# A change to a kernel

A Trainium2 kernel in Tile. Each change is traced through the code before it is run; then its result is given, and at the end why.

## The inputs

The reference program's inputs, by name, type and shape:

~~~text
L0_attn_x: float32 [16, 256, 128]
L0_attn_Wq: float32 [128, 128]
L0_attn_bq: float32 [128]
L0_attn_Wk: float32 [128, 32]
L0_attn_bk: float32 [32]
L0_attn_Wv: float32 [128, 32]
L0_attn_bv: float32 [32]
L0_attn_Wo: float32 [128, 128]
L0_attn_bo: float32 [128]
L0_ffn_gate_w: float32 [8, 128]
L0_ffn_experts_gate_up: float32 [8, 352, 128]
L0_ffn_experts_down: float32 [8, 128, 176]
L0_ffn_shared_gate_w: float32 [352, 128]
L0_ffn_shared_up_w: float32 [352, 128]
L0_ffn_shared_down_w: float32 [128, 352]
L0_ffn_shared_expert_gate_w: float32 [1, 128]
L1_attn_W_DQ: float32 [128, 32]
L1_attn_b_DQ: float32 [32]
L1_attn_W_UQ: float32 [32, 1024]
L1_attn_b_UQ: float32 [1024]
L1_attn_W_DKV: float32 [128, 32]
L1_attn_b_DKV: float32 [32]
L1_attn_W_UK: float32 [32, 1024]
L1_attn_b_UK: float32 [1024]
L1_attn_W_UV: float32 [32, 1024]
L1_attn_b_UV: float32 [1024]
L1_attn_W_QR: float32 [32, 256]
L1_attn_b_QR: float32 [256]
L1_attn_W_KR: float32 [128, 32]
L1_attn_b_KR: float32 [32]
L1_attn_W_O: float32 [1024, 128]
L1_attn_b_O: float32 [128]
L1_ffn_W1: float32 [128, 32]
L1_ffn_b1: float32 [32]
L1_ffn_W2: float32 [32, 8]
L1_ffn_b2: float32 [8]
L1_ffn_Wa: float32 [8, 128, 512]
L1_ffn_Wb: float32 [8, 512, 128]
~~~

## The kernel

This version passes the check below.

~~~python
import math
from contextlib import ExitStack
import concourse.bass as bass
import concourse.tile as tile
from concourse import mybir
from concourse.bass import ds, ts
from concourse.masks import make_identity
from concourse._compat import with_exitstack
F32 = mybir.dt.float32
I32 = mybir.dt.int32
AF = mybir.ActivationFunctionType
ALU = mybir.AluOpType
AX = mybir.AxisListType
PSUM = bass.MemoryType.PSUM
P = 128
D = 128
SEQ = 256
TB = 512
NB = TB // SEQ
NTT = TB // P
NST = SEQ // P
EPS = 1e-5
E0, I0, SI0, K0 = 8, 176, 352, 2
R0 = E0 * I0 + SI0
NK0 = (R0 + P - 1) // P
H0, G0, J0, HD0 = 16, 4, 4, 8
SCALE0 = HD0 ** 0.5
H1, DK1, DR1, DC1 = 8, 128, 32, 32
NQ1 = DC1 + DR1
SCALE1 = 1.0 / math.sqrt(DK1 + DR1)
Z1, FF1, RH1, K1 = 8, 512, 32, 3
NF1 = FF1 // P
@with_exitstack
def macaron_kernel(ctx: ExitStack, tc: tile.TileContext, a: dict, out: bass.AP):
    nc = tc.nc
    x = a["x"]
    NT = x.shape[0]
    NBLK = NT // TB
    cpool = ctx.enter_context(tc.tile_pool(name="const", bufs=1))
    small = ctx.enter_context(tc.tile_pool(name="small", bufs=3))
    pre = ctx.enter_context(tc.tile_pool(name="pre", bufs=2))
    wpool = ctx.enter_context(tc.tile_pool(name="zonew", bufs=9))
    psa = ctx.enter_context(tc.tile_pool(name="psa", bufs=2, space=PSUM))
    psb = ctx.enter_context(tc.tile_pool(name="psb", bufs=4, space=PSUM))
    def pa(shape):
        return psa.tile(shape, F32, tag="pa", name="pa")
    def pb(shape):
        return psb.tile(shape, F32, tag="pb", name="pb")
    xs = []
    for t in range(NBLK):
        xt = cpool.tile([P, NTT, D], F32, tag=f"x{t}", name=f"x{t}")
        nc.sync.dma_start(xt, x[ts(t, TB), :].rearrange("(i p) f -> p i f", p=P))
        xs.append(xt)
    def load(name, shape=None, start=0):
        src = a[name]
        t = cpool.tile(list(shape or src.shape), F32, tag=name, name=name)
        nc.gpsimd.dma_start(t[start : start + src.shape[0]], src)
        return t
    def load_rows(name):
        src = a[name]
        t = cpool.tile([P, src.shape[0]], F32, tag=name, name=name)
        nc.gpsimd.dma_start(t, src.partition_broadcast(P))
        return t
    ident = cpool.tile([P, P], F32, tag="ident", name="ident")
    make_identity(nc, ident)
    below = cpool.tile([P, E0, E0], F32, tag="below", name="below")
    nc.vector.memset(below, 0.0)
    for i in range(1, E0):
        nc.vector.memset(below[:, i, 0:i], 1.0)
    w_rt = load("w_rt")
    w_gu = cpool.tile([P, 2 * R0], F32, tag="w_gu", name="w_gu")
    for p in range(E0 // 2 + 1):
        cols = slice(p * 4 * I0, (p + 1) * 4 * I0)
        nc.gpsimd.dma_start(w_gu[:, cols], a["w_gu"][:, cols])
    w_dn = load("w_dn")
    w_q0, w_k0, w_v0, w_o0 = load("w_q0"), load("w_k0"), load("w_v0"), load("w_o0")
    b_q0, b_k0 = load("b_q0"), load("b_k0")
    b_v0, b_o0 = load_rows("b_v0"), load_rows("b_o0")
    w_r1, b_r1, w_r2, b_r2 = load("w_r1"), load("b_r1"), load("w_r2"), load_rows("b_r2")
    iota8 = cpool.tile([P, K1, Z1], F32, tag="iota8", name="iota8")
    ranks = cpool.tile([P, K1, Z1], F32, tag="ranks", name="ranks")
    for e in range(Z1):
        nc.vector.memset(iota8[:, :, e], float(e))
    for k in range(K1):
        nc.vector.memset(ranks[:, k, :], float(k))
    w_dq, b_dq = load("w_dq"), load("b_dq")
    w_dk, b_dk, b_dv = load("w_dk"), load("b_dk"), load_rows("b_dv")
    mq = cpool.tile([P, 2, NQ1 + 2], F32, tag="mq", name="mq")
    nc.vector.memset(mq[:, :, NQ1 + 1 : NQ1 + 2], 0.0)
    nc.gpsimd.dma_start(mq[:, :, DC1 : 2 * DC1], a["w_qr"])
    b_mq = cpool.tile([NQ1 + 2, H1], F32, tag="b_mq", name="b_mq")
    nc.vector.memset(b_mq[NQ1 : NQ1 + 2], 0.0)
    nc.gpsimd.dma_start(b_mq[DC1 : 2 * DC1], a["b_qr"])
    w_vo = cpool.tile([P, 2, D], F32, tag="w_vo", name="w_vo")
    b_vo = cpool.tile([P, D], F32, tag="b_vo", name="b_vo")
    ones = cpool.tile([P, DC1], F32, tag="ones", name="ones")
    nc.gpsimd.memset(ones, 1.0)
    def mla_weights(once):
        def load1(name):
            t = once.tile(list(a[name].shape), F32, tag=name, name=name)
            nc.gpsimd.dma_start(t, a[name])
            return t
        w_uq, w_uk, w_uv = load1("w_uq"), load1("w_uk"), load1("w_uv")
        b_uv, w_o1 = load1("b_uv"), load1("w_o1")
        b_o1 = once.tile([P, D], F32, tag="b_o1", name="b_o1")
        nc.gpsimd.dma_start(b_o1, a["b_o1"].partition_broadcast(P))
        b_uvx = once.tile([P, H1, P], F32, tag="b_uvx", name="b_uvx")
        pm = pb([P, 2, DC1 + 1])
        for h in range(H1):
            nc.tensor.matmul(
                pm[ts(h % 4, DC1), h // 4, :],
                w_uq[:, h, 0:DC1],
                w_uk[:, h, :],
                start=True,
                stop=True,
            )
        nc.vector.tensor_copy(mq[:, :, 0:DC1], pm[:, :, 0:DC1])
        nc.vector.tensor_copy(mq[:, :, NQ1 : NQ1 + 1], pm[:, :, DC1 : DC1 + 1])
        pm = pb([DC1 + 1, H1])
        for h in range(H1):
            nc.tensor.matmul(
                pm[:, h : h + 1],
                w_uk[:, h, :],
                w_uq[:, h, DC1 : DC1 + 1],
                start=True,
                stop=True,
            )
        nc.vector.tensor_copy(b_mq[0:DC1], pm[0:DC1])
        nc.vector.tensor_copy(b_mq[NQ1 : NQ1 + 1], pm[DC1 : DC1 + 1])
        pw = pb([P, 2, D])
        for h in range(H1):
            c, e = divmod(h, 2)
            nc.tensor.matmul(
                pw[ts(c, DC1), e, :], w_uv[:, h, :], w_o1[:, h, :], start=True, stop=True
            )
        nc.vector.tensor_copy(w_vo, pw)
        nc.vector.tensor_copy(b_uvx, b_uv.unsqueeze(2).to_broadcast([P, H1, P]))
        pv = pb([P, D])
        for h in range(H1):
            nc.tensor.matmul(
                pv, b_uvx[:, h, :], w_o1[:, h, :], start=(h == 0), stop=(h == H1 - 1)
            )
        nc.vector.tensor_tensor(b_vo, pv, b_o1, ALU.add)
    def transpose4(src, dst):
        pt = pb([P, NTT, P])
        for i in range(NTT):
            nc.tensor.transpose(pt[:, i, :], src[:, i, :], ident)
        nc.vector.tensor_copy(dst, pt.rearrange("p i f -> p (i f)"))
    def layernorm(t):
        xt = xs[t]
        st = small.tile([P, NTT, 6], F32, name="ln_st")
        mv = small.tile([P, NTT, 2], F32, name="ln_mv")
        for i in range(NTT):
            nc.vector.bn_stats(st[:, i, :], xt[:, i, :])
            nc.vector.bn_aggr(mv[:, i, :], st[:, i, :])
        var = small.tile([P, NTT], F32, name="ln_var")
        nc.vector.tensor_scalar(var, mv[:, :, 1], EPS, None, ALU.add)
        sd = small.tile([P, NTT], F32, name="ln_sd")
        nc.scalar.activation(sd, var, AF.Sqrt)
        y = small.tile([P, NTT], F32, name="ln_y")
        nc.vector.reciprocal(y, sd)
        z = small.tile([P, NTT], F32, name="ln_z")
        nc.vector.tensor_tensor(z, y, y, ALU.mult)
        nc.vector.tensor_tensor(z, z, var, ALU.mult)
        nc.vector.tensor_scalar(z, z, -0.5, 1.5, ALU.mult, ALU.add)
        nc.vector.tensor_tensor(y, y, z, ALU.mult)
        xn = pre.tile([P, NTT, D], F32, name="xn")
        for i in range(NTT):
            nc.vector.tensor_scalar(
                xn[:, i, :], xt[:, i, :], mv[:, i, 0:1], y[:, i : i + 1], ALU.subtract, ALU.mult
            )
        xnT = pre.tile([P, TB], F32, name="xnT")
        transpose4(xn, xnT)
        return xnT
    def softmax(dst, logits, n):
        shape = [P, n, E0]
        m = small.tile([P, n], F32, name="sm_m")
        nc.vector.tensor_reduce(m, logits, AX.X, ALU.max)
        ex = small.tile(shape, F32, name="sm_e")
        nc.vector.tensor_tensor(ex, logits, m.unsqueeze(2).to_broadcast(shape), ALU.subtract)
        nc.scalar.activation(ex, ex, AF.Exp)
        s = small.tile([P, n], F32, name="sm_s")
        nc.vector.tensor_reduce(s, ex, AX.X, ALU.add)
        nc.vector.reciprocal(s, s)
        nc.vector.tensor_tensor(dst, ex, s.unsqueeze(2).to_broadcast(shape), ALU.mult)
    def rank_of(s, n):
        shape = [P, n, E0, E0]
        s_j = s.unsqueeze(2).to_broadcast(shape)
        s_i = s.unsqueeze(3).to_broadcast(shape)
        eq = small.tile(shape, F32, name="kt_eq")
        nc.vector.tensor_tensor(eq, s_j, s_i, ALU.is_equal)
        nc.vector.tensor_tensor(eq, eq, below.unsqueeze(1).to_broadcast(shape), ALU.mult)
        gt = small.tile(shape, F32, name="kt_gt")
        nc.vector.tensor_tensor(gt, s_j, s_i, ALU.is_gt)
        nc.vector.tensor_tensor(gt, gt, eq, ALU.add)
        rank = small.tile([P, n, E0], F32, name="kt_rank")
        nc.vector.tensor_reduce(rank, gt, AX.X, ALU.add)
        return rank
    def keep_top(dst, s, n, k):
        rank = rank_of(s, n)
        nc.vector.tensor_scalar(rank, rank, float(k), None, ALU.is_lt)
        nc.vector.tensor_tensor(dst, rank, s, ALU.mult)
    def add_half(t, yT):
        py = pb([P, NTT, D])
        for i in range(NTT):
            nc.tensor.transpose(py[:, i, :], yT[:, ts(i, P)], ident)
        nc.vector.scalar_tensor_tensor(
            xs[t].rearrange("p i f -> p (i f)"),
            py.rearrange("p i f -> p (i f)"),
            0.5,
            xs[t].rearrange("p i f -> p (i f)"),
            ALU.mult,
            ALU.add,
        )
    def tick(seqs, phases, n):
        for phase, lag in phases:
            if 0 <= n - lag < len(seqs):
                phase(seqs[n - lag])
    def moe_pre(t):
        xnT = layernorm(t)
        lg = pb([P, NTT, E0 + 1])
        for i in range(NTT):
            nc.tensor.matmul(lg[:, i, :], xnT[:, ts(i, P)], w_rt, start=True, stop=True)
        sc = small.tile([P, NTT, E0], F32, name="moe_sc")
        softmax(sc, lg[:, :, 0:E0], NTT)
        w = small.tile([P, NTT, E0], F32, name="moe_w")
        keep_top(w, sc, NTT, K0)
        ws = small.tile([P, NTT], F32, name="moe_ws")
        nc.vector.tensor_copy(ws, lg[:, :, E0])
        nc.scalar.activation(ws, ws, AF.Exp, scale=-1.0)
        nc.vector.tensor_scalar(ws, ws, 1.0, None, ALU.add)
        nc.vector.reciprocal(ws, ws)
        return xnT, w, ws
    def moe(pool, t, xnT, w, ws):
        hT = pool.tile([P, NK0, TB], F32, name="hT", bufs=2)
        def up(i):
            h = pool.tile([P, R0], F32, name="h", bufs=2)
            lhsT = xnT[:, ts(i, P)]
            for p in range(E0 // 2 + 1):
                ps = pa([P, 2, TB])
                for c in range(2):
                    nc.tensor.matmul(
                        ps[:, c, 0 : 2 * I0],
                        lhsT,
                        w_gu[:, ts(2 * p + c, 2 * I0)],
                        start=True,
                        stop=True,
                    )
                sg = pool.tile([P, 2, I0], F32, name="sg", bufs=3)
                if p < E0 // 2:
                    nc.scalar.activation(sg, ps[:, :, 0:I0], AF.Silu)
                    for c in range(2):
                        e = 2 * p + c
                        nc.vector.scalar_tensor_tensor(
                            h[:, ts(e, I0)],
                            sg[:, c, :],
                            w[:, i, e : e + 1],
                            ps[:, c, I0 : 2 * I0],
                            ALU.mult,
                            ALU.mult,
                        )
                else:
                    sgf = sg.rearrange("p c f -> p (c f)")
                    nc.scalar.activation(sgf, ps[:, 0, 0:SI0], AF.Silu)
                    nc.vector.scalar_tensor_tensor(
                        h[:, E0 * I0 : R0],
                        sgf,
                        ws[:, i : i + 1],
                        ps[:, 1, 0:SI0],
                        ALU.mult,
                        ALU.mult,
                    )
            return h
        def turn(i, h):
            for k0 in range(0, NK0, 4):
                ks = range(k0, min(k0 + 4, NK0))
                pt = pb([P, 4, P])
                for k in ks:
                    n = min(P, R0 - k * P)
                    nc.tensor.transpose(pt[0:n, k - k0, :], h[:, k * P : k * P + n], ident)
                whole = [k for k in ks if (k + 1) * P <= R0]
                dst = hT[:, k0 : k0 + len(whole), ts(i, P)]
                copy = nc.vector.tensor_copy if (k0 // 4) % 2 == 0 else nc.scalar.copy
                copy(dst, pt[:, 0 : len(whole), :])
                for k in ks:
                    if k not in whole:
                        n = R0 - k * P
                        copy(hT[0:n, k, ts(i, P)], pt[0:n, k - k0, :])
        last = None
        for i in range(NTT):
            h = up(i)
            if last is not None:
                turn(*last)
            last = (i, h)
        turn(*last)
        py = pb([P, TB])
        for k in range(NK0):
            n = min(P, R0 - k * P)
            nc.tensor.matmul(
                py, w_dn[0:n, k, :], hT[0:n, k, :], start=(k == 0), stop=(k == NK0 - 1)
            )
        yT = pool.tile([P, TB], F32, name="yT", bufs=2)
        nc.scalar.copy(yT, py)
        add_half(t, yT)
    def gqa_pre(t):
        return (layernorm(t),)
    def gqa(pool, t, xnT):
        xt = xs[t]
        nc.gpsimd.tensor_tensor(
            xt, xt, b_o0.unsqueeze(1).to_broadcast([P, NTT, D]), ALU.add
        )
        qT = pool.tile([P, TB], F32, name="qT", bufs=2)
        pq = pb([P, TB])
        nc.tensor.matmul(pq, w_q0, xnT, start=True, stop=True)
        nc.vector.tensor_scalar(qT, pq, b_q0, 1.0 / SCALE0, ALU.add, ALU.mult)
        kT = pool.tile([P, J0, TB], F32, name="kT", bufs=2)
        for j0 in range(0, J0, 2):
            pk = pa([P, 2, TB])
            for j in range(2):
                nc.tensor.matmul(pk[:, j, :], w_k0[:, j0 + j, :], xnT, start=True, stop=True)
            for j in range(2):
                nc.scalar.activation(
                    kT[:, j0 + j, :], pk[:, j, :], AF.Identity, bias=b_k0[:, j0 + j : j0 + j + 1]
                )
        v = pool.tile([P, NTT, TB], F32, name="v", bufs=2)
        for i in range(NTT):
            pv = pb([P, TB])
            nc.tensor.matmul(pv, xnT[:, ts(i, P)], w_v0, start=True, stop=True)
            nc.vector.tensor_tensor(v[:, i, :], pv, b_v0, ALU.add)
        def weights(b, g, sums):
            rows = slice(32 * g, 32 * g + 32)
            pr = []
            for st in range(NST):
                sc = pa([P, J0, SEQ])
                for j0 in range(0, J0, 2):
                    nc.tensor.matmul(
                        sc[:, j0 : j0 + 2, :],
                        qT[rows, ts(b * NST + st, P)],
                        kT[rows, j0 : j0 + 2, ts(b, SEQ)],
                        start=True,
                        stop=True,
                    )
                nm = small.tile([P, J0], F32, name="nm0", bufs=4)
                nc.vector.tensor_reduce(nm, sc, AX.X, ALU.max, negate=True)
                p = pool.tile([P, J0, SEQ], F32, name="p", bufs=4)
                for j in range(J0):
                    h = g * J0 + j
                    nc.scalar.activation(
                        p[:, j, :],
                        sc[:, j, :],
                        AF.Exp,
                        bias=nm[:, j : j + 1],
                        accum_out=sums[:, st, h : h + 1],
                    )
                pr.append(p)
            return pr
        def values(b, g, pr, po):
            rows = slice(32 * g, 32 * g + 32)
            pT = pool.tile([P, J0 * NST, SEQ], F32, name="pT", bufs=2)
            for st in range(NST):
                for half in range(2):
                    pt = pb([P, 2, NST, P])
                    for j in range(2):
                        for s in range(NST):
                            nc.tensor.transpose(
                                pt[:, j, s, :], pr[st][:, 2 * half + j, ts(s, P)], ident
                            )
                    dst = pT[:, ts(half, 4), ts(st, P)]
                    src = pt.rearrange("p j s q -> p (j s) q")
                    if half == 0:
                        nc.vector.tensor_copy(dst, src)
                    else:
                        nc.scalar.copy(dst, src)
            for n in range(J0 * NST):
                j, s = divmod(n, NST)
                nc.tensor.matmul(
                    po[rows, :],
                    v[:, b * NST + s, g * P + j * 32 : g * P + j * 32 + 32],
                    pT[:, n, :],
                    start=(n == 0),
                    stop=(n == J0 * NST - 1),
                )
        def finish(b, sums, po):
            rs = small.tile([P, NST, H0], F32, name="rs0")
            nc.vector.reciprocal(rs, sums)
            rx = small.tile([P, NST, H0, HD0], F32, name="rx0")
            nc.vector.tensor_copy(rx, rs.unsqueeze(3).to_broadcast([P, NST, H0, HD0]))
            pr = pb([P, NST, P])
            for st in range(NST):
                nc.tensor.transpose(
                    pr[:, st, :], rx[:, st].rearrange("p h d -> p (h d)"), ident
                )
            rT = pool.tile([P, SEQ], F32, name="rT", bufs=2)
            nc.scalar.copy(rT, pr.rearrange("p s q -> p (s q)"))
            oT = pool.tile([P, SEQ], F32, name="oT", bufs=2)
            nc.vector.tensor_tensor(oT, po, rT, ALU.mult)
            py = pb([P, NST, D])
            for st in range(NST):
                nc.tensor.matmul(py[:, st, :], oT[:, ts(st, P)], w_o0, start=True, stop=True)
            dst = xt[:, ts(b, NST), :]
            nc.vector.tensor_tensor(dst, dst, py, ALU.add)
        for b in range(NB):
            sums = small.tile([P, NST, H0], F32, name="sums0")
            po = pb([P, SEQ])
            last = None
            for g in range(G0):
                pr = weights(b, g, sums)
                if last is not None:
                    values(b, *last, po)
                last = (g, pr)
            values(b, *last, po)
            finish(b, sums, po)
    def zones_pre(t):
        xnT = layernorm(t)
        pooled = small.tile([P, NB], F32, name="pooled")
        nc.vector.tensor_reduce(
            pooled, xnT.rearrange("p (b s) -> p b s", b=NB), AX.X, ALU.add
        )
        ph = pb([RH1, NB])
        nc.tensor.matmul(ph, w_r1, pooled, start=True, stop=True)
        hr = small.tile([RH1, NB], F32, name="hr")
        nc.scalar.activation(hr, ph, AF.Tanh, bias=b_r1, scale=1.0 / SEQ)
        hx = small.tile([RH1, NB, P], F32, name="hx")
        nc.vector.tensor_copy(hx, hr.unsqueeze(2).to_broadcast([RH1, NB, P]))
        pl = pb([P, NB, Z1])
        for b in range(NB):
            nc.tensor.matmul(pl[:, b, :], hx[:, b, :], w_r2, start=True, stop=True)
        lg = small.tile([P, NB, Z1], F32, name="zone_lg")
        nc.vector.tensor_tensor(
            lg, pl, b_r2.unsqueeze(1).to_broadcast([P, NB, Z1]), ALU.add
        )
        sc = small.tile([P, NB, Z1], F32, name="zone_sc")
        softmax(sc, lg, NB)
        rank = rank_of(sc, NB)
        w = small.tile([P, NB, K1], F32, name="zone_w")
        zi = small.tile([P, NB, K1], F32, name="zone_zi")
        shape = [P, K1, Z1]
        for b in range(NB):
            eq = small.tile(shape, F32, name="zone_eq")
            nc.vector.tensor_tensor(
                eq, rank[:, b, :].unsqueeze(1).to_broadcast(shape), ranks, ALU.is_equal
            )
            pick = small.tile(shape, F32, name="zone_pick")
            nc.vector.tensor_tensor(pick, eq, iota8, ALU.mult)
            nc.vector.tensor_reduce(zi[:, b, :], pick, AX.X, ALU.add)
            nc.vector.tensor_tensor(
                pick, eq, sc[:, b, :].unsqueeze(1).to_broadcast(shape), ALU.mult
            )
            nc.vector.tensor_reduce(w[:, b, :], pick, AX.X, ALU.add)
        number = small.tile([P, NB, K1], I32, name="zone_no")
        nc.vector.tensor_copy(number, zi)
        mats = []
        for b in range(NB):
            for k in range(K1):
                e = nc.sync.value_load(number[0:1, b, k : k + 1], min_val=0, max_val=Z1 - 1)
                m = wpool.tile([P, 2, FF1], F32, name="zone_m")
                nc.sync.dma_start(m, a["w_z"][ds(e, 1)].rearrange("o p c f -> p (o c) f"))
                mats.append(m)
        tot = small.tile([P, NB], F32, name="zone_tot")
        nc.vector.tensor_reduce(tot, w, AX.X, ALU.add)
        nc.vector.reciprocal(tot, tot)
        nc.vector.tensor_tensor(w, w, tot.unsqueeze(2).to_broadcast([P, NB, K1]), ALU.mult)
        return xnT, w, mats
    def zones(pool, t, xnT, w, mats):
        res = pool.tile([P, TB], F32, name="zres", bufs=2)
        acc = {b: xnT[:, ts(b, SEQ)] for b in range(NB)}
        def up(b, k):
            ps = pa([P, NF1, SEQ])
            for f in range(NF1):
                nc.tensor.matmul(
                    ps[:, f, :],
                    mats[b * K1 + k][:, 0, ts(f, P)],
                    xnT[:, ts(b, SEQ)],
                    start=True,
                    stop=True,
                )
            h = pool.tile([P, NF1, SEQ], F32, name="zh", bufs=4)
            nc.scalar.activation(h, ps, AF.Gelu_apprx_tanh)
            return h
        def down(b, k, h):
            pz = pb([P, SEQ])
            for f in range(NF1):
                nc.tensor.matmul(
                    pz,
                    mats[b * K1 + k][:, 1, ts(f, P)],
                    h[:, f, :],
                    start=(f == 0),
                    stop=(f == NF1 - 1),
                )
            if k == K1 - 1:
                new = res[:, ts(b, SEQ)]
            else:
                new = pool.tile([P, SEQ], F32, name="acc", bufs=4)
            nc.vector.scalar_tensor_tensor(
                new, pz, w[:, b, k : k + 1], acc[b], ALU.mult, ALU.add
            )
            acc[b] = new
        last = None
        for b in range(NB):
            for k in range(K1):
                h = up(b, k)
                if last is not None:
                    down(*last)
                last = (b, k, h)
        down(*last)
        add_half(t, res)
    def mla_pre(t):
        return (layernorm(t),)
    mla_seqs = []
    mla_tiles = []
    def mla(pool, t, xnT):
        xt = xs[t]
        nc.gpsimd.tensor_tensor(
            xt, xt, b_vo.unsqueeze(1).to_broadcast([P, NTT, D]), ALU.add
        )
        if t < 2:
            qa = pool.tile([P, H1, TB], F32, tag=f"qa{t}", name=f"qa{t}", bufs=1)
            (nc.vector, nc.gpsimd)[t].memset(qa[NQ1:P], 0.0)
            kt = pool.tile([P, TB], F32, tag=f"kt{t}", name=f"kt{t}", bufs=1)
            nc.vector.memset(kt[NQ1:P], 0.0)
            nc.vector.memset(kt[NQ1 : NQ1 + 2], 1.0)
            mla_tiles.append((qa, kt))
        qa, kt = mla_tiles[t % 2]
        cq = pool.tile([P, TB], F32, name="cq", bufs=2)
        pc = pb([P, TB])
        nc.tensor.matmul(pc, w_dq, xnT, start=True, stop=True)
        nc.vector.tensor_scalar(cq, pc, b_dq, None, ALU.add)
        pk = pb([NQ1, TB])
        nc.tensor.matmul(pk, w_dk, xnT, start=True, stop=True)
        nc.scalar.activation(kt[0:NQ1, :], pk, AF.Identity, bias=b_dk)
        cv = pool.tile([P, NTT, DC1], F32, name="cv", bufs=2)
        pv = pb([P, NTT, DC1])
        for i in range(NTT):
            nc.tensor.matmul(
                pv[:, i, :], xnT[:, ts(i, P)], w_dk[:, 0:DC1], start=True, stop=True
            )
        nc.vector.tensor_tensor(
            cv, pv, b_dv.unsqueeze(1).to_broadcast([P, NTT, DC1]), ALU.add
        )
        for half in range(2):
            pq = [pa([NQ1 + 2, 2, TB]) for _ in range(2)]
            for r in range(4):
                rows = ts(r, DC1)
                nc.tensor.matmul(
                    pq[r // 2][:, r % 2, :], mq[rows, half, :], cq[rows, :], start=True, stop=True
                )
            for r in range(4):
                h = 4 * half + r
                src, bias = pq[r // 2][:, r % 2, :], b_mq[:, h : h + 1]
                if r % 2 == 0:
                    nc.vector.tensor_scalar(qa[0 : NQ1 + 2, h, :], src, bias, None, ALU.add)
                else:
                    nc.scalar.activation(qa[0 : NQ1 + 2, h, :], src, AF.Identity, bias=bias)
        def largest(q):
            b = q["b"]
            nm = small.tile([P, NST, H1], F32, name="nm1", bufs=3)
            for st in range(NST):
                for h0 in range(0, H1, 4):
                    sc = pa([P, 4, SEQ])
                    for h in range(4):
                        nc.tensor.matmul(
                            sc[:, h, :],
                            qa[:, h0 + h, ts(b * NST + st, P)],
                            kt[:, ts(b, SEQ)],
                            start=True,
                            stop=True,
                        )
                    nc.vector.tensor_reduce(
                        nm[:, st, h0 : h0 + 4], sc, AX.X, ALU.max, negate=True
                    )
            pn = pb([H1, NST, P])
            for st in range(NST):
                nc.tensor.transpose(pn[:, st, :], nm[:, st, :], ident)
            nmT = small.tile([H1, SEQ], F32, name="nmT1", bufs=3)
            nc.vector.tensor_copy(nmT, pn.rearrange("h s q -> h (s q)"))
            nc.sync.dma_start(qa[NQ1 + 1 : NQ1 + 2, :, ts(b, SEQ)], nmT)
        def weights(q):
            b, kt, qa = q["b"], q["kt"], q["qa"]
            pT = q["pool"].tile([P, NST, H1, SEQ], F32, name="pT1", bufs=2)
            for s in range(NST):
                for h0 in range(0, H1, 4):
                    sc = pa([P, 4, SEQ])
                    for h in range(0, 4, 2):
                        nc.tensor.matmul(
                            sc[:, h : h + 2, :],
                            kt[:, ts(b * NST + s, P)],
                            qa[:, h0 + h : h0 + h + 2, ts(b, SEQ)],
                            start=True,
                            stop=True,
                        )
                    nc.scalar.activation(pT[:, s, h0 : h0 + 4, :], sc, AF.Exp, scale=SCALE1)
            q["pT"] = pT
        def values(q):
            b, cv, pT = q["b"], q["cv"], q["pT"]
            po, ps = pb([P, 2, SEQ]), pb([P, 2, SEQ])
            for s in range(NST):
                for to, w in ((po, cv[:, b * NST + s, :]), (ps, ones)):
                    for c in range(4):
                        nc.tensor.matmul(
                            to[ts(c, DC1)],
                            w,
                            pT[:, s, 2 * c : 2 * c + 2, :],
                            start=(s == 0),
                            stop=(s == NST - 1),
                        )
            rs = q["pool"].tile([P, 2, SEQ], F32, name="rs1", bufs=2)
            nc.vector.reciprocal(rs, ps)
            oT = q["pool"].tile([P, 2, SEQ], F32, name="oT1", bufs=2)
            nc.vector.tensor_tensor(oT, po, rs, ALU.mult)
            q["oT"] = oT
        def project(q):
            oT = q["oT"]
            py = pb([P, NST, D])
            for st in range(NST):
                for e in range(2):
                    nc.tensor.matmul(
                        py[:, st, :],
                        oT[:, e, ts(st, P)],
                        w_vo[:, e, :],
                        start=(e == 0),
                        stop=(e == 1),
                    )
            dst = q["xt"][:, ts(q["b"], NST), :]
            nc.vector.tensor_tensor(dst, dst, py, ALU.add)
        phases = [(largest, 0), (project, 3), (weights, 1), (values, 2)]
        for b in range(NB):
            mla_seqs.append(dict(b=b, kt=kt, qa=qa, cv=cv, xt=xt, pool=pool))
            tick(mla_seqs, phases, len(mla_seqs) - 1)
        if t == NBLK - 1:
            for n in range(3):
                tick(mla_seqs, phases, len(mla_seqs) + n)
    stages = [
        (moe_pre, moe),
        (gqa_pre, gqa),
        (moe_pre, moe),
        (zones_pre, zones),
        (mla_pre, mla),
        (zones_pre, zones),
    ]
    steps = [(s, t) for s in range(len(stages)) for t in range(NBLK)]
    ready = stages[0][0](0)
    pool_ctx = None
    for n, (s, t) in enumerate(steps):
        if t == 0:
            if pool_ctx is not None:
                pool_ctx.__exit__(None, None, None)
            if s == 1:
                with tc.tile_pool(name="once", bufs=1, reuse_waits="tile") as once:
                    mla_weights(once)
            pool_ctx = tc.tile_pool(name=f"stage{s}", bufs=2, reuse_waits="tile")
            pool = pool_ctx.__enter__()
        now = ready
        if n + 1 < len(steps):
            s1, t1 = steps[n + 1]
            ready = stages[s1][0](t1)
        stages[s][1](pool, t, *now)
        if s == len(stages) - 1:
            nc.sync.dma_start(out[ts(t, TB), :].rearrange("(i p) f -> p i f", p=P), xs[t])
    pool_ctx.__exit__(None, None, None)
def _layout(inputs):
    import numpy as np
    g = {k: np.asarray(v) for k, v in inputs.items()}
    f32 = np.float32
    a = {"x": g["L0_attn_x"].reshape(-1, D)}
    gu = g["L0_ffn_experts_gate_up"].reshape(E0 * 2 * I0, D)
    rows = np.concatenate([gu, g["L0_ffn_shared_gate_w"], g["L0_ffn_shared_up_w"]])
    a["w_gu"] = rows.T
    down = np.zeros((NK0 * P, D), f32)
    down[: E0 * I0] = g["L0_ffn_experts_down"].transpose(0, 2, 1).reshape(E0 * I0, D)
    down[E0 * I0 : R0] = g["L0_ffn_shared_down_w"].T
    a["w_dn"] = down.reshape(NK0, P, D).transpose(1, 0, 2)
    a["w_rt"] = np.concatenate([g["L0_ffn_gate_w"], g["L0_ffn_shared_expert_gate_w"]]).T
    a["w_q0"] = g["L0_attn_Wq"]
    a["b_q0"] = g["L0_attn_bq"].reshape(P, 1)
    wk = g["L0_attn_Wk"].reshape(D, G0, HD0)
    bk = g["L0_attn_bk"].reshape(G0, HD0)
    wv = g["L0_attn_Wv"].reshape(D, G0, HD0)
    bv = g["L0_attn_bv"].reshape(G0, HD0)
    k_w = np.zeros((D, J0, G0, J0, HD0), f32)
    k_b = np.zeros((G0, J0, HD0, J0), f32)
    v_w = np.zeros((D, G0, J0, J0, HD0), f32)
    v_b = np.zeros((G0, J0, J0, HD0), f32)
    for j in range(J0):
        k_w[:, j, :, j] = wk
        k_b[:, j, :, j] = bk
        v_w[:, :, j, j] = wv
        v_b[:, j, j] = bv
    a["w_k0"] = k_w.reshape(D, J0, P)
    a["b_k0"] = k_b.reshape(P, J0)
    a["w_v0"] = v_w.reshape(D, TB)
    a["b_v0"] = v_b.reshape(TB)
    a["w_o0"] = g["L0_attn_Wo"].reshape(J0, G0, HD0, D).transpose(1, 0, 2, 3).reshape(P, D)
    a["b_o0"] = g["L0_attn_bo"]
    a["w_r1"] = g["L1_ffn_W1"]
    a["b_r1"] = g["L1_ffn_b1"].reshape(RH1, 1)
    a["w_r2"] = g["L1_ffn_W2"]
    a["b_r2"] = g["L1_ffn_b2"]
    wb = g["L1_ffn_Wb"].reshape(Z1, NF1, P, D).transpose(0, 2, 1, 3).reshape(Z1, P, FF1)
    a["w_z"] = np.stack([g["L1_ffn_Wa"], wb], axis=2)
    def heads(w, b):
        w = np.concatenate([w, b[None]])
        return w.reshape(-1, H1, DK1).transpose(2, 1, 0)
    a["w_dq"] = np.tile(g["L1_attn_W_DQ"], (1, 4))
    a["b_dq"] = np.tile(g["L1_attn_b_DQ"], 4).reshape(P, 1)
    a["w_dk"] = np.concatenate([g["L1_attn_W_DKV"], g["L1_attn_W_KR"]], axis=1)
    a["b_dk"] = np.concatenate([g["L1_attn_b_DKV"], g["L1_attn_b_KR"]]).reshape(NQ1, 1)
    a["b_dv"] = g["L1_attn_b_DKV"]
    a["w_uq"] = heads(g["L1_attn_W_UQ"], g["L1_attn_b_UQ"])
    a["w_uk"] = heads(g["L1_attn_W_UK"], g["L1_attn_b_UK"])
    qr = g["L1_attn_W_QR"].reshape(DC1, 2, 4, DR1)
    a["w_qr"] = qr.transpose(2, 0, 1, 3).reshape(P, 2, DR1)
    a["b_qr"] = g["L1_attn_b_QR"].reshape(H1, DR1).T
    a["w_uv"] = g["L1_attn_W_UV"].reshape(DC1, H1, DK1).transpose(2, 1, 0)
    a["b_uv"] = g["L1_attn_b_UV"].reshape(H1, DK1).T
    a["w_o1"] = g["L1_attn_W_O"].reshape(H1, DK1, D).transpose(1, 0, 2)
    a["b_o1"] = g["L1_attn_b_O"]
    return {k: np.ascontiguousarray(v) for k, v in a.items()}
def kernel(**inputs):
    import concourse.bacc as _bacc
    from concourse.bass_utils import run_bass_kernel_spmd as _run
    shape = inputs["L0_attn_x"].shape
    nc = _bacc.Bacc("TRN2", target_bir_lowering=False, num_devices=1)
    arrays, args = {}, {}
    for name, arr in _layout(inputs).items():
        arrays[f"in_{name}_dram"] = arr
        args[name] = nc.dram_tensor(
            f"in_{name}_dram", arr.shape, mybir.dt.from_np(arr.dtype), kind="ExternalInput"
        ).ap()
    n = math.prod(shape[:-1])
    out = nc.dram_tensor("out_0_dram", (n, shape[-1]), F32, kind="ExternalOutput").ap()
    with tile.TileContext(nc) as tc:
        macaron_kernel(tc, args, out)
    r = _run(nc, [arrays], core_ids=[0])
    return r.results[0]["out_0_dram"].reshape(shape)
~~~

## The check

Each version is built for the chip and then run in the instruction-level simulator with its race detector on. The run must end, and the outputs must be finite and agree with the reference within bounds. A version can fail by a data race, a semaphore race, a deadlock, NaN or inf, wrong values, a read of memory that it has not written, or a refusal by the build. The simulator fills memory that was never written with NaN and refuses most reads of bytes that still belong to an earlier tile. Tile gives a tile its slot at its first write; tiles of one tag take their slots in the order in which the code first writes them, while other ready work may be reordered; a deadlock over slots is found when the kernel is built. The race detector takes semaphore waits and drains, with what follows from them, as order. Queue order serves between TensorE's matmuls and transposes, except in the row-tile case below; on another engine it does not order a compute instruction's write after an earlier compute instruction's read, whatever the distance. It also counts as data races, when nothing orders them, two engines on one PSUM bank and 32-partition quadrant, reads included; two matmuls from different row tiles of one tiling mode into one bank and quadrant; and two Pool instructions in which different Q7 cores both read or both write the same 16 partitions, the cores being counted from each operand's start partition. A wait on an engine's compute instruction covers its earlier compute instructions. Most reads of SBUF or PSUM bytes last written under another tensor's name are refused, padding included.

## Change 1, to the kernel above

~~~diff
--- before.py
+++ after.py
@@ -40,10 +40,10 @@
     small = ctx.enter_context(tc.tile_pool(name="small", bufs=3))
     pre = ctx.enter_context(tc.tile_pool(name="pre", bufs=2))
     wpool = ctx.enter_context(tc.tile_pool(name="zonew", bufs=9))
-    psa = ctx.enter_context(tc.tile_pool(name="psa", bufs=2, space=PSUM))
-    psb = ctx.enter_context(tc.tile_pool(name="psb", bufs=4, space=PSUM))
-    def pa(shape):
-        return psa.tile(shape, F32, tag="pa", name="pa")
+    psb = ctx.enter_context(tc.tile_pool(name="psb", bufs=2, space=PSUM))
+    psum = {}
+    def pa(shape, kind="pa"):
+        return psum[kind].tile(shape, F32, tag=kind, name=kind)
     def pb(shape):
         return psb.tile(shape, F32, tag="pb", name="pb")
     xs = []
@@ -75,6 +75,8 @@
     w_dn = load("w_dn")
     w_q0, w_k0, w_v0, w_o0 = load("w_q0"), load("w_k0"), load("w_v0"), load("w_o0")
     b_q0, b_k0 = load("b_q0"), load("b_k0")
+    b_qs = cpool.tile([P, J0], F32, tag="b_qs", name="b_qs")
+    nc.vector.tensor_scalar(b_qs, b_q0, 1.0 / SCALE0, None, ALU.mult)
     b_v0, b_o0 = load_rows("b_v0"), load_rows("b_o0")
     w_r1, b_r1, w_r2, b_r2 = load("w_r1"), load("b_r1"), load("w_r2"), load_rows("b_r2")
     iota8 = cpool.tile([P, K1, Z1], F32, tag="iota8", name="iota8")
@@ -155,10 +157,9 @@
             nc.vector.bn_aggr(mv[:, i, :], st[:, i, :])
         var = small.tile([P, NTT], F32, name="ln_var")
         nc.vector.tensor_scalar(var, mv[:, :, 1], EPS, None, ALU.add)
-        sd = small.tile([P, NTT], F32, name="ln_sd")
-        nc.scalar.activation(sd, var, AF.Sqrt)
         y = small.tile([P, NTT], F32, name="ln_y")
-        nc.vector.reciprocal(y, sd)
+        nc.scalar.activation(y, var, AF.Ln)
+        nc.scalar.activation(y, y, AF.Exp, scale=-0.5)
         z = small.tile([P, NTT], F32, name="ln_z")
         nc.vector.tensor_tensor(z, y, y, ALU.mult)
         nc.vector.tensor_tensor(z, z, var, ALU.mult)
@@ -304,112 +305,171 @@
         add_half(t, yT)
     def gqa_pre(t):
         return (layernorm(t),)
+    gqa_seqs = []
     def gqa(pool, t, xnT):
         xt = xs[t]
         nc.gpsimd.tensor_tensor(
             xt, xt, b_o0.unsqueeze(1).to_broadcast([P, NTT, D]), ALU.add
         )
-        qT = pool.tile([P, TB], F32, name="qT", bufs=2)
-        pq = pb([P, TB])
-        nc.tensor.matmul(pq, w_q0, xnT, start=True, stop=True)
-        nc.vector.tensor_scalar(qT, pq, b_q0, 1.0 / SCALE0, ALU.add, ALU.mult)
-        kT = pool.tile([P, J0, TB], F32, name="kT", bufs=2)
-        for j0 in range(0, J0, 2):
-            pk = pa([P, 2, TB])
-            for j in range(2):
-                nc.tensor.matmul(pk[:, j, :], w_k0[:, j0 + j, :], xnT, start=True, stop=True)
-            for j in range(2):
+        kt = pool.tile([P, TB], F32, name="kT", bufs=2)
+        pk = pb([P, TB])
+        nc.tensor.matmul(pk, w_k0, xnT, start=True, stop=True)
+        nc.scalar.activation(kt, pk, AF.Identity, bias=b_k0)
+        qa = pool.tile([P, J0, TB], F32, name="qT", bufs=2)
+        for j in range(J0):
+            pq = pb([P, TB])
+            nc.tensor.matmul(pq, w_q0[:, j, :], xnT, start=True, stop=True)
+            if j % 2 == 0:
+                nc.vector.tensor_scalar(
+                    qa[:, j, :], pq, b_q0[:, j : j + 1], 1.0 / SCALE0, ALU.add, ALU.mult
+                )
+            else:
                 nc.scalar.activation(
-                    kT[:, j0 + j, :], pk[:, j, :], AF.Identity, bias=b_k0[:, j0 + j : j0 + j + 1]
-                )
-        v = pool.tile([P, NTT, TB], F32, name="v", bufs=2)
+                    qa[:, j, :],
+                    pq,
+                    AF.Identity,
+                    bias=b_qs[:, j : j + 1],
+                    scale=1.0 / SCALE0,
+                )
+        v = pool.tile([P, NTT, P], F32, name="v", bufs=3)
+        pv = pb([P, NTT, P])
         for i in range(NTT):
-            pv = pb([P, TB])
-            nc.tensor.matmul(pv, xnT[:, ts(i, P)], w_v0, start=True, stop=True)
-            nc.vector.tensor_tensor(v[:, i, :], pv, b_v0, ALU.add)
-        def weights(b, g, sums):
-            rows = slice(32 * g, 32 * g + 32)
-            pr = []
+            nc.tensor.matmul(pv[:, i, :], xnT[:, ts(i, P)], w_v0, start=True, stop=True)
+        nc.vector.tensor_tensor(v, pv, b_v0.unsqueeze(1).to_broadcast([P, NTT, P]), ALU.add)
+        def score(q, sc, st, g, j):
+            b, kt, qa = q["b"], q["kt"], q["qa"]
+            rows = ts(g, 32)
+            nc.tensor.matmul(
+                sc[:, j % 2, :],
+                qa[rows, j, ts(b * NST + st, P)],
+                kt[rows, ts(b, SEQ)],
+                start=True,
+                stop=True,
+            )
+        def again(q, sc, s, g, half):
+            b, kt, qa = q["b"], q["kt"], q["qa"]
+            rows = ts(g, 32)
+            nc.tensor.matmul(
+                sc,
+                kt[rows, ts(b * NST + s, P)],
+                qa[rows, ts(half, 2), ts(b, SEQ)],
+                start=True,
+                stop=True,
+            )
+        def units(half, new, old):
+            if new is not None and half == 0:
+                new["nm"] = small.tile([P, NST, G0, J0], F32, name="nm0", bufs=3)
+            if old is not None:
+                old["pT", half] = old["pool"].tile(
+                    [P, NST, G0, 2 * SEQ], F32, name="pT", bufs=3
+                )
+            for s in range(NST):
+                for g0 in range(0, G0, 2):
+                    g1 = G0 - 2 - g0
+                    scores, exps = [], []
+                    for c in range(2):
+                        if new is not None:
+                            scores.append(pa([P, 2, SEQ], "score"))
+                            score(new, scores[c], s, g1 + c, 2 * half)
+                        if old is not None:
+                            exps.append(pa([P, 2 * SEQ], "exp"))
+                            again(old, exps[c], s, g0 + c, half)
+                    for c in range(2):
+                        if new is not None:
+                            score(new, scores[c], s, g1 + c, 2 * half + 1)
+                            nc.vector.tensor_reduce(
+                                new["nm"][:, s, g1 + c, ts(half, 2)],
+                                scores[c],
+                                AX.X,
+                                ALU.max,
+                                negate=True,
+                            )
+                        if old is not None:
+                            nc.scalar.activation(
+                                old["pT", half][:, s, g0 + c, :], exps[c], AF.Exp
+                            )
+        def send_largest(q):
+            b, qa, nm = q["b"], q["qa"], q["nm"]
+            pn = pb([H0, NST, P])
             for st in range(NST):
-                sc = pa([P, J0, SEQ])
-                for j0 in range(0, J0, 2):
+                nc.tensor.transpose(
+                    pn[:, st, :], nm[:, st].rearrange("p g j -> p (g j)"), ident
+                )
+            nmT = small.tile([H0, SEQ], F32, name="nmT0", bufs=3)
+            nc.vector.tensor_copy(nmT, pn.rearrange("h s q -> h (s q)"))
+            for g in range(G0):
+                r = 32 * g + HD0
+                nc.sync.dma_start(qa[r : r + 1, :, ts(b, SEQ)], nmT[ts(g, J0), :])
+        def values(q, half):
+            b, v, pT = q["b"], q["v"], q["pT", half]
+            if half == 0:
+                q["ov"] = q["pool"].tile([P, J0, SEQ], F32, name="ov", bufs=2)
+            po = pb([P, 2, SEQ])
+            for s in range(NST):
+                for g in range(G0):
                     nc.tensor.matmul(
-                        sc[:, j0 : j0 + 2, :],
-                        qT[rows, ts(b * NST + st, P)],
-                        kT[rows, j0 : j0 + 2, ts(b, SEQ)],
-                        start=True,
-                        stop=True,
+                        po[ts(g, 32)],
+                        v[:, b * NST + s, ts(g, 32)],
+                        pT[:, s, g, :],
+                        start=(s == 0),
+                        stop=(s == NST - 1),
                     )
-                nm = small.tile([P, J0], F32, name="nm0", bufs=4)
-                nc.vector.tensor_reduce(nm, sc, AX.X, ALU.max, negate=True)
-                p = pool.tile([P, J0, SEQ], F32, name="p", bufs=4)
+            copy = nc.vector.tensor_copy if half == 0 else nc.scalar.copy
+            copy(q["ov"][:, ts(half, 2), :], po)
+        def over_sums(q):
+            on = q["pool"].tile([P, NST, J0, G0, HD0], F32, name="on", bufs=2)
+            for st in range(NST):
+                pt = pb([P, J0, G0, 32])
                 for j in range(J0):
-                    h = g * J0 + j
-                    nc.scalar.activation(
-                        p[:, j, :],
-                        sc[:, j, :],
-                        AF.Exp,
-                        bias=nm[:, j : j + 1],
-                        accum_out=sums[:, st, h : h + 1],
+                    nc.tensor.transpose(
+                        pt[:, j].rearrange("p g f -> p (g f)"), q["ov"][:, j, ts(st, P)], ident
                     )
-                pr.append(p)
-            return pr
-        def values(b, g, pr, po):
-            rows = slice(32 * g, 32 * g + 32)
-            pT = pool.tile([P, J0 * NST, SEQ], F32, name="pT", bufs=2)
-            for st in range(NST):
-                for half in range(2):
-                    pt = pb([P, 2, NST, P])
-                    for j in range(2):
-                        for s in range(NST):
-                            nc.tensor.transpose(
-                                pt[:, j, s, :], pr[st][:, 2 * half + j, ts(s, P)], ident
-                            )
-                    dst = pT[:, ts(half, 4), ts(st, P)]
-                    src = pt.rearrange("p j s q -> p (j s) q")
-                    if half == 0:
-                        nc.vector.tensor_copy(dst, src)
-                    else:
-                        nc.scalar.copy(dst, src)
-            for n in range(J0 * NST):
-                j, s = divmod(n, NST)
-                nc.tensor.matmul(
-                    po[rows, :],
-                    v[:, b * NST + s, g * P + j * 32 : g * P + j * 32 + 32],
-                    pT[:, n, :],
-                    start=(n == 0),
-                    stop=(n == J0 * NST - 1),
-                )
-        def finish(b, sums, po):
-            rs = small.tile([P, NST, H0], F32, name="rs0")
-            nc.vector.reciprocal(rs, sums)
-            rx = small.tile([P, NST, H0, HD0], F32, name="rx0")
-            nc.vector.tensor_copy(rx, rs.unsqueeze(3).to_broadcast([P, NST, H0, HD0]))
+                rs = small.tile([P, J0, G0], F32, name="rs0")
+                nc.vector.reciprocal(rs, pt[:, :, :, HD0])
+                nc.vector.tensor_tensor(
+                    on[:, st],
+                    pt[:, :, :, 0:HD0],
+                    rs.unsqueeze(3).to_broadcast([P, J0, G0, HD0]),
+                    ALU.mult,
+                )
+            q["on"] = on
+        def turned(q):
             pr = pb([P, NST, P])
             for st in range(NST):
                 nc.tensor.transpose(
-                    pr[:, st, :], rx[:, st].rearrange("p h d -> p (h d)"), ident
-                )
-            rT = pool.tile([P, SEQ], F32, name="rT", bufs=2)
-            nc.scalar.copy(rT, pr.rearrange("p s q -> p (s q)"))
-            oT = pool.tile([P, SEQ], F32, name="oT", bufs=2)
-            nc.vector.tensor_tensor(oT, po, rT, ALU.mult)
+                    pr[:, st, :], q["on"][:, st].rearrange("p j g d -> p (j g d)"), ident
+                )
+            oT = q["pool"].tile([P, NST, P], F32, name="oT", bufs=2)
+            nc.scalar.copy(oT, pr)
+            q["oT"] = oT
+        def project(q):
             py = pb([P, NST, D])
             for st in range(NST):
-                nc.tensor.matmul(py[:, st, :], oT[:, ts(st, P)], w_o0, start=True, stop=True)
-            dst = xt[:, ts(b, NST), :]
+                nc.tensor.matmul(py[:, st, :], q["oT"][:, st, :], w_o0, start=True, stop=True)
+            dst = q["xt"][:, ts(q["b"], NST), :]
             nc.vector.tensor_tensor(dst, dst, py, ALU.add)
+        def at(n):
+            return gqa_seqs[n] if 0 <= n < len(gqa_seqs) else None
+        def step(n):
+            new, old, older, oldest = at(n), at(n - 2), at(n - 3), at(n - 4)
+            for half in range(2):
+                units(half, new, old)
+                if half == 0 and oldest is not None:
+                    turned(oldest)
+                if older is not None:
+                    values(older, half)
+            if oldest is not None:
+                project(oldest)
+            if new is not None:
+                send_largest(new)
+            if older is not None:
+                over_sums(older)
         for b in range(NB):
-            sums = small.tile([P, NST, H0], F32, name="sums0")
-            po = pb([P, SEQ])
-            last = None
-            for g in range(G0):
-                pr = weights(b, g, sums)
-                if last is not None:
-                    values(b, *last, po)
-                last = (g, pr)
-            values(b, *last, po)
-            finish(b, sums, po)
+            gqa_seqs.append(dict(b=b, kt=kt, qa=qa, v=v, xt=xt, pool=pool))
+            step(len(gqa_seqs) - 1)
+        if t == NBLK - 1:
+            for n in range(4):
+                step(len(gqa_seqs) + n)
     def zones_pre(t):
         xnT = layernorm(t)
         pooled = small.tile([P, NB], F32, name="pooled")
@@ -592,7 +652,7 @@
             q["pT"] = pT
         def values(q):
             b, cv, pT = q["b"], q["cv"], q["pT"]
-            po, ps = pb([P, 2, SEQ]), pb([P, 2, SEQ])
+            po, ps = pa([P, 2, SEQ], "values"), pa([P, 2, SEQ], "values")
             for s in range(NST):
                 for to, w in ((po, cv[:, b * NST + s, :]), (ps, ones)):
                     for c in range(4):
@@ -630,25 +690,31 @@
             for n in range(3):
                 tick(mla_seqs, phases, len(mla_seqs) + n)
     stages = [
-        (moe_pre, moe),
-        (gqa_pre, gqa),
-        (moe_pre, moe),
-        (zones_pre, zones),
-        (mla_pre, mla),
-        (zones_pre, zones),
+        (moe_pre, moe, dict(pa=3)),
+        (gqa_pre, gqa, dict(score=3, exp=3)),
+        (moe_pre, moe, dict(pa=3)),
+        (zones_pre, zones, dict(pa=3)),
+        (mla_pre, mla, dict(pa=2, values=2)),
+        (zones_pre, zones, dict(pa=3)),
     ]
     steps = [(s, t) for s in range(len(stages)) for t in range(NBLK)]
     ready = stages[0][0](0)
-    pool_ctx = None
+    stage_ctx = None
     for n, (s, t) in enumerate(steps):
         if t == 0:
-            if pool_ctx is not None:
-                pool_ctx.__exit__(None, None, None)
+            if stage_ctx is not None:
+                stage_ctx.close()
             if s == 1:
                 with tc.tile_pool(name="once", bufs=1, reuse_waits="tile") as once:
                     mla_weights(once)
-            pool_ctx = tc.tile_pool(name=f"stage{s}", bufs=2, reuse_waits="tile")
-            pool = pool_ctx.__enter__()
+            stage_ctx = ExitStack()
+            pool = stage_ctx.enter_context(
+                tc.tile_pool(name=f"stage{s}", bufs=2, reuse_waits="tile")
+            )
+            for kind, bufs in stages[s][2].items():
+                psum[kind] = stage_ctx.enter_context(
+                    tc.tile_pool(name=f"{kind}{s}", bufs=bufs, space=PSUM, reuse_waits="tile")
+                )
         now = ready
         if n + 1 < len(steps):
             s1, t1 = steps[n + 1]
@@ -656,7 +722,7 @@
         stages[s][1](pool, t, *now)
         if s == len(stages) - 1:
             nc.sync.dma_start(out[ts(t, TB), :].rearrange("(i p) f -> p i f", p=P), xs[t])
-    pool_ctx.__exit__(None, None, None)
+    stage_ctx.close()
 def _layout(inputs):
     import numpy as np
     g = {k: np.asarray(v) for k, v in inputs.items()}
@@ -670,26 +736,23 @@
     down[E0 * I0 : R0] = g["L0_ffn_shared_down_w"].T
     a["w_dn"] = down.reshape(NK0, P, D).transpose(1, 0, 2)
     a["w_rt"] = np.concatenate([g["L0_ffn_gate_w"], g["L0_ffn_shared_expert_gate_w"]]).T
-    a["w_q0"] = g["L0_attn_Wq"]
-    a["b_q0"] = g["L0_attn_bq"].reshape(P, 1)
-    wk = g["L0_attn_Wk"].reshape(D, G0, HD0)
-    bk = g["L0_attn_bk"].reshape(G0, HD0)
-    wv = g["L0_attn_Wv"].reshape(D, G0, HD0)
-    bv = g["L0_attn_bv"].reshape(G0, HD0)
-    k_w = np.zeros((D, J0, G0, J0, HD0), f32)
-    k_b = np.zeros((G0, J0, HD0, J0), f32)
-    v_w = np.zeros((D, G0, J0, J0, HD0), f32)
-    v_b = np.zeros((G0, J0, J0, HD0), f32)
-    for j in range(J0):
-        k_w[:, j, :, j] = wk
-        k_b[:, j, :, j] = bk
-        v_w[:, :, j, j] = wv
-        v_b[:, j, j] = bv
-    a["w_k0"] = k_w.reshape(D, J0, P)
-    a["b_k0"] = k_b.reshape(P, J0)
-    a["w_v0"] = v_w.reshape(D, TB)
-    a["b_v0"] = v_b.reshape(TB)
-    a["w_o0"] = g["L0_attn_Wo"].reshape(J0, G0, HD0, D).transpose(1, 0, 2, 3).reshape(P, D)
+    def columns(w, heads):
+        out = np.zeros((w.shape[0], G0, 32), f32)
+        out[:, :, :HD0] = w.reshape(w.shape[0], -1, HD0)[:, heads]
+        return out.reshape(w.shape[0], P)
+    each = np.arange(G0)
+    wq, bq = g["L0_attn_Wq"], g["L0_attn_bq"][None]
+    a["w_q0"] = np.stack([columns(wq, each * J0 + j) for j in range(J0)], axis=1)
+    a["b_q0"] = np.concatenate([columns(bq, each * J0 + j) for j in range(J0)]).T
+    a["w_k0"] = columns(g["L0_attn_Wk"], each)
+    b_k = columns(g["L0_attn_bk"][None], each).reshape(G0, 32)
+    b_k[:, HD0] = 1.0
+    a["b_k0"] = b_k.reshape(P, 1)
+    a["w_v0"] = columns(g["L0_attn_Wv"], each)
+    b_v = columns(g["L0_attn_bv"][None], each).reshape(G0, 32)
+    b_v[:, HD0] = 1.0
+    a["b_v0"] = b_v.reshape(P)
+    a["w_o0"] = g["L0_attn_Wo"]
     a["b_o0"] = g["L0_attn_bo"]
     a["w_r1"] = g["L1_ffn_W1"]
     a["b_r1"] = g["L1_ffn_b1"].reshape(RH1, 1)
~~~

### Trace

1. Hunks in order.
 - Pools: `psa` is removed, `psb` drops from four bufs to two, and `pa(shape, kind)` looks up `psum[kind]`.
 - Constants: new `b_qs` [P, 4].
 - `layernorm`: Sqrt and reciprocal become Ln, then Exp with scale -0.5; `ln_sd` goes.
 - `gqa`: rewritten as a pipeline over `gqa_seqs` with kinds "score" and "exp", tiles kT, qT, v, pT, ov, on, oT, and a DMA into `qa`.
 - `mla` `values`: po and ps move to kind "values".
 - Stages: each opens its own PSUM pools in `stage_ctx`.
 - `_layout`: new w_q0, b_q0, w_k0, b_k0, w_v0, b_v0, w_o0.

2. PSUM banks.
 - A `pa` tile is [P, 2, 512], [NQ1 + 2, 2, 512] or [P, 4, 256] F32, 4 KiB, two banks. Moe and zones use 3×2+2 = 8.
 - Gqa: score [P, 2, 256] and exp [P, 512] take one bank each, 3+3+2 = 8.
 - Mla: 2×2+2+2 = 8.
 All fit exactly. Is a closed kind ever used? Gqa leaves `psum["pa"]` pointing at stage 0's closed pool, but it asks only for "score" and "exp"; the pre functions and `mla_weights` call only `pb`. Stage 2 sets "pa" again.

3. Can two `pb` slots deadlock? A user would need three live at once.
 - `moe_pre` holds lg until `nc.vector.tensor_copy(ws, lg[:, :, E0])` and takes no other pb meanwhile.
 - Mla's pc, pk, pv, pn and py are each read before the next is written.
 - Moe's final py is copied to yT before `add_half` takes one.
 - In gqa, `values` fills po and copies it; `turned`, `project`, `send_largest` and `over_sums` do likewise.
 One live tile at a time suffices. Mla's po and ps are both live, and "values" has two slots.

4. Layernorm. `activation(y, var, AF.Ln)` then `activation(y, y, AF.Exp, scale=-0.5)` gives var^-0.5; var includes EPS, so the log is finite when bn_aggr's variance is not negative. The Newton lines on z refine y. Tile orders the in-place use.

5. Layout, by hand.
 - `columns(wq, each*J0+j)` puts head 4g+j at columns 32g..32g+7, zeros after; the stack is [128, 4, 128], and b_q0 is [128, 4].
 - Old qT rows 32g+8j held head 4g+j, matched with K group g, so the pairing is unchanged.
 - Old w_o0 took Wo as (J0, G0, HD0) and moved g first. The new `on` is ordered (j, g, d), so plain `L0_attn_Wo` fits.
 - b_k is 1.0 at row 32g+8 and b_v is 1.0 at column 32g+8.
 Scaling: VectorE gives (pq+b)/SCALE0; ScalarE gives pq/SCALE0 + b_qs, with `b_qs` written from the loaded `b_q0`. These agree.

6. The max row. qa row 32g+8 starts at 0 from zero weight and bias, so the first scores are q·k. The reduce writes `nm[:, s, g1+c, ts(half, 2)]`; s in {0,1}, g1 in {2,0}, c and half cover all 16 heads. The transpose gives row 4g+j, and `nmT[ts(g, J0), :]` [4, 256] goes to `qa[r:r+1, :, ts(b, SEQ)]` [1, 4, 256] with r = 8, 40, 72, 104: same element order. `again` then computes score + nm·1, i.e. score minus max. All rows in each K=32 slice are written.

7. Row tiles. Could different row tiles meet in one bank? First trip, half 0, s=0, g0=0: score row tiles 2 and 3, exp row tiles 0 and 1. Each scores[c] gets j=0 and j=1 of one g, and each exps[c] gets one matmul. Slot reuse waits for the reduce or Exp, which waited for the old matmul; so the new row tile is ordered by semaphores, not by the queue. The second score matmul's `start=True` clears the bank's bits, but nothing accumulates there. In `values`, groups are full-K matmuls into quadrant g; start at s=0 and add at s=1 stay independent, since the Trainium skill's PSUM page makes the zero region bank × quadrant.

8. Three-slot queues. Trip one takes score slots 0 and 1; trip two takes 2, then 0 after scores[0]'s reduce. That reduce needs only earlier matmuls, although j=1 is issued after exps[1]. exps[1] can wait only for an older Exp. No cycle.

9. SBUF lifetimes.
 - Block t serves steps 2t and 2t+1. `again` at lag 2 reads qT/kT through step 2t+3, before block t+2 writes: two slots fit.
 - v is read at lag 3 through step 2t+4, inside block t+2, so three are live, and bufs=3.
 - pT: entering a step, older half 0 and half 1 are live; `units(0)` takes the third slot, `values(older, 0)` frees one, `units(1)` takes it.
 - `on` lives into the next step with two slots; ov and oT end in their own step.

10. Is the residual complete when next read? `ready` for (2, 0) runs before gqa(NBLK-1). Block 0's sequences are projected at steps 4 and 5, in block 2, so NBLK ≥ 4 is needed. The passing mla projects sequences 0 and 1 at steps 3 and 4 with the same early `zones_pre(0)`; step 4 in block 2 forces NBLK ≥ 4 there too. The drain of four steps ends with oldest = len-1, before `moe_pre(1)`.

11. Normalisation. v's column of ones makes po row 32g+8 the sum of exponentials; `reciprocal(rs, pt[:, :, :, HD0])` reads it after the transpose. The multiply has one PSUM input and one SBUF input, legal. All of ov is written by two halves before `over_sums`.

12. Operands of unequal written shape: `again` has out [P, 512] with rhs [32, 2, 256], and `values` has out [32, 2, 256] with rhs [128, 512]. Both have 512 columns in one bank, in matching order. Whether the builder insists on equal dims is not printed; the Trainium skill does not say. A small residual doubt of refusal.

13. Space. The gqa pool is kT 4, qT 16, v 6, pT 48, ov 8, on 2, oT 2, about 86 KiB against about 72 before and about 81 for mla. The peak grows by a few KiB, while w_k0, w_v0, b_v0 and `rx0` shrink by several. A full total needs NBLK; growth is small.

14. DMA into `qa`: it writes one row per g over sequence b's columns, after that sequence's scores have read them; sequence b=1 uses other columns. Tile draws the read-before-write and write-before-`again` waits, two steps apart.

15. Weighing: no certain fault appears. The riskiest new access is the DMA of nmT into `qa` read back by `again`, closed by Tile's dependency on those bytes and by two qT slots covering lag 2. Next is the reuse of score banks across row tiles, closed by the reduce that frees each tile. Unequal matmul shapes leave the main doubt, a build refusal. The forecast is a pass.

Verdict before the run: it passes the check (chance of passing: 81 in 100).

### Result

The version passed the check. It also gave the right result on a Trainium2 chip.

## Why change 1 passed

A near version failed with a data race:

~~~text
PsumBankConflict: PSUM bank conflict (core 0): PE WRITE(exp_3065) and the earlier PE WRITE(exp_3065) both use PSUM bank 6, partitions 0-31, and nothing orders them: the earlier instruction is PE instruction #1097 and engine PE is only synchronized with PE instructions through #1083. PSUM collision: two Tensor Engine matmuls from different row tiles (stationary operands at SBUF partitions 0 and 32, tiling mode 32x128) write the same PSUM bank quadrant (partitions 0-127 and 0-127) without ordering. The PE array runs different row tiles of one tiling mode concurrently; on trn2 this is NRT error 1004 (PSUM_COLLISION) at 4 or more fp32 columns per matmul and silently wrong sums at 1-2 columns.
[cut]
~~~

From that version to this one (the hunks that bear on the fault; one other is left out):

~~~diff
--- before.py
+++ after.py
@@ -337,39 +337,23 @@
             nc.tensor.matmul(pv[:, i, :], xnT[:, ts(i, P)], w_v0, start=True, stop=True)
         nc.vector.tensor_tensor(v, pv, b_v0.unsqueeze(1).to_broadcast([P, NTT, P]), ALU.add)
-        def score_unit(q, u):
-            st, g0, j0 = u
+        def score(q, sc, st, g, j):
             b, kt, qa = q["b"], q["kt"], q["qa"]
-            sc = pa([P, 2, 2, SEQ], "score")
-            for j in range(2):
-                for g in range(2):
-                    rows = ts(g0 + g, 32)
-                    nc.tensor.matmul(
-                        sc[:, g, j, :],
-                        qa[rows, j0 + j, ts(b * NST + st, P)],
-                        kt[rows, ts(b, SEQ)],
-                        start=True,
-                        stop=True,
-                    )
-                if j == 0:
-                    yield
-            nc.vector.tensor_reduce(
-                q["nm"][:, st, g0 : g0 + 2, j0 : j0 + 2], sc, AX.X, ALU.max, negate=True
-            )
-            yield
-        def exp_unit(q, u):
-            s, g0, half, j = u
+            rows = ts(g, 32)
+            nc.tensor.matmul(
+                sc[:, j % 2, :],
+                qa[rows, j, ts(b * NST + st, P)],
+                kt[rows, ts(b, SEQ)],
+                start=True,
+                stop=True,
+            )
+        def again(q, sc, s, g, half):
             b, kt, qa = q["b"], q["kt"], q["qa"]
-            sc = pa([P, 2, SEQ], "exp")
-            for g in range(2):
-                rows = ts(g0 + g, 32)
-                nc.tensor.matmul(
-                    sc[:, g],
-                    kt[rows, ts(b * NST + s, P)],
-                    qa[rows, 2 * half + j, ts(b, SEQ)],
-                    start=True,
-                    stop=True,
-                )
-            nc.scalar.activation(
-                q["pT", half][:, s, g0 : g0 + 2, ts(j, SEQ)], sc, AF.Exp
+            rows = ts(g, 32)
+            nc.tensor.matmul(
+                sc,
+                kt[rows, ts(b * NST + s, P)],
+                qa[rows, ts(half, 2), ts(b, SEQ)],
+                start=True,
+                stop=True,
             )
         def units(half, new, old):
@@ -382,10 +366,27 @@
             for s in range(NST):
                 for g0 in range(0, G0, 2):
-                    score = new and score_unit(new, (s, G0 - 2 - g0, 2 * half))
-                    for j in range(2):
-                        if score is not None:
-                            next(score)
+                    g1 = G0 - 2 - g0
+                    scores, exps = [], []
+                    for c in range(2):
+                        if new is not None:
+                            scores.append(pa([P, 2, SEQ], "score"))
+                            score(new, scores[c], s, g1 + c, 2 * half)
                         if old is not None:
-                            exp_unit(old, (s, g0, half, j))
+                            exps.append(pa([P, 2 * SEQ], "exp"))
+                            again(old, exps[c], s, g0 + c, half)
+                    for c in range(2):
+                        if new is not None:
+                            score(new, scores[c], s, g1 + c, 2 * half + 1)
+                            nc.vector.tensor_reduce(
+                                new["nm"][:, s, g1 + c, ts(half, 2)],
+                                scores[c],
+                                AX.X,
+                                ALU.max,
+                                negate=True,
+                            )
+                        if old is not None:
+                            nc.scalar.activation(
+                                old["pT", half][:, s, g0 + c, :], exps[c], AF.Exp
+                            )
         def send_largest(q):
             b, qa, nm = q["b"], q["qa"], q["nm"]
~~~

The place most likely to break was the `exp` bank. Each K=32 matmul takes its row tile from `rows = ts(g, 32)`, and row tiles of one tiling mode run concurrently. The skill pages and the check agree that queue order does not order two of them in one bank and quadrant.

In the near version, `sc = pa([P, 2, SEQ], "exp")` is 2×256×4 bytes = 2 KiB, one bank. Its loop `for g in range(2)` wrote `sc[:, g]` from row tiles `g0` and `g0 + 1`, with one ScalarE read after both. The message gives both writes as `exp_3065`, bank 6, stationary operands at partitions 0 and 32, so `g0` = 0.

That version's `score` tile escaped: `[P, 2, 2, SEQ]` spans two banks and `g` selects the bank.

Here `exps.append(pa([P, 2 * SEQ], "exp"))` stands inside `for c in range(2)`, and `again` fills that bank with a single matmul for `g0 + c`. Each `scores[c]` bank takes both its j matmuls from the one row tile `g1 + c`. A later row tile reaches a slot only after the Exp or the reduce has read it, and Tile makes that wait a semaphore.

The trace in hindsight. The forecast was right. Step 7 decided it: it asked whether different row tiles meet in one bank, and found one `g` per score or exp tile and a semaphore at each reuse. Recounted: all three bank budgets come to 8; the stage pools come to 86, 72 and 81 KiB; the lags give two qT, three v and three pT slots. Steps 10 and 13 did not work out NBLK, which is 4096 / 512 = 8; step 10's inference from mla gives NBLK ≥ 4 correctly. Step 13's list leaves out growth in `w_q0` (1.5 KiB) and the new `nmT0` (3 KiB). Step 12 left the builder's handling of unequal operand shapes open; the pass settles that and the space.

To carry over. When K=32 matmuls of one tiling mode at different start partitions are packed into PSUM tiles, compute each tile's bytes per partition and check that no 2 KiB bank and quadrant takes two row tiles without a wait or an explicit drain between them; queue order on TensorE does not serve there.
